# A change to a kernel

A Trainium2 kernel in Tile. Each change is traced through the code before it is run; then its result is given, and at the end why.

## The inputs

The reference program's inputs, by name, type and shape:

~~~text
x: float32 [64, 128, 160]
ctx_2048: float32 [64, 77, 256]
fside_S_0: float32 [128]
L0_xattn_to_q_w: float32 [160, 160]
L0_xattn_to_k_w: float32 [256, 160]
L0_xattn_to_v_w: float32 [256, 160]
L0_xattn_to_k_object_w: float32 [256, 160]
L0_xattn_to_v_object_w: float32 [256, 160]
L0_xattn_to_k_others_w: float32 [256, 160]
L0_xattn_to_v_others_w: float32 [256, 160]
L0_xattn_to_k_ip_w: float32 [256, 160]
L0_xattn_to_v_ip_w: float32 [256, 160]
L0_xattn_to_out_w: float32 [160, 160]
L0_xattn_to_out_b: float32 [160]
L1_xattn_Wq: float32 [160, 160]
L1_xattn_Wk: float32 [256, 160]
L1_xattn_Wv: float32 [256, 160]
L1_xattn_Wk_ip: float32 [256, 160]
L1_xattn_Wv_ip: float32 [256, 160]
L1_xattn_Wout: float32 [160, 160]
L1_xattn_bout: float32 [160]
L2_xattn_Wq: float32 [160, 160]
L2_xattn_Wk: float32 [160, 256]
L2_xattn_Wv: float32 [160, 256]
L2_xattn_Wk_ip: float32 [160, 256]
L2_xattn_Wv_ip: float32 [160, 256]
L2_xattn_Wo: float32 [160, 160]
L2_xattn_bo: float32 [160]
L3_xattn_W_q: float32 [160, 160]
L3_xattn_W_k: float32 [256, 160]
L3_xattn_W_v: float32 [256, 160]
L3_xattn_W_k_ip: float32 [256, 160]
L3_xattn_W_v_ip: float32 [256, 160]
L3_xattn_W_out: float32 [160, 160]
L3_xattn_b_out: float32 [160]
~~~

## The kernel

This version passes the check below. Parts that the changes do not touch are left out, as marked.

~~~python
import math
from contextlib import ExitStack
import numpy as np
import concourse.bass as bass
import concourse.tile as tile
from concourse import mybir
from concourse._compat import with_exitstack
F32 = mybir.dt.float32
F16 = mybir.dt.float16
AF = mybir.ActivationFunctionType
ALU = mybir.AluOpType
AX = mybir.AxisListType
PSUM = bass.MemoryType.PSUM
DRAM = bass.MemoryType.DRAM
H, D, C = 20, 8, 160
S, T, CE = 128, 77, 256
NIP, TT = 4, 73
NG, GH = 7, 3
GW = GH * T
SCALE = 1.0 / math.sqrt(D)
MROW = 96
KST = MROW + H
G = 4
NQ = G * S
TOK = G * T
PB = 2
PQ = PB * S
PT = PB * T
NSTR = (6, 4)
DT1 = {"load": 6.0, "x": 8.0, "q": 14.0, "A": 6.0, "m": 6.0, "B": 6.0, "n": 6.0}
DT2 = {"load": 6.0, "x": 8.0, "q": 14.0, "A": 6.0, "m": 6.0, "K": 8.0, "n": 10.0}
KVDT = 4.0
OFF = (24.0, 20.0)
def nheads(g):
    return min(GH, H - GH * g)
def tile_off(g, i):
    return 0 if i == 0 else nheads(g) * T - 128
def host_consts():
    kmask = np.zeros((72, GH), np.float32)
# ... lines 40 to 55 left out
    for g in range(NG):
        ty = 1 if g == NG - 1 else 0
        for i in range(2):
            for j in range(GH):
                jj = j if j < nheads(g) else 0
                vinit[:, g, i, 24 + j] = vmask[:, ty, i, jj * D]
    mv1 = np.zeros((128, H, 86), np.float16)
    mv1[:TT, :, 85] = 1.0
    vipm = np.zeros((80, H), np.float32)
    for n in range(NIP):
        for h in range(H):
            vipm[n * H + h, h] = 1.0
# ... lines 68 to 71 left out
def xattn_kernel(ctx: ExitStack, tc: tile.TileContext, a: dict, out: bass.AP, layers=(0, 1, 2, 3)):
    nc = tc.nc
    x, ctx_t = a["x"], a["ctx_2048"]
    B = x.shape[0]
    NGRP = B // G
    NBT = min(B, 32)
    NA = B // NBT
    pools = {}
    def pool(name, bufs=1, space=None):
        kw = {"space": space} if space is not None else {}
        return ctx.enter_context(tc.tile_pool(name=name, bufs=bufs, **kw))
    cst = pool("cst")
    dram = pool("dram", 1, DRAM)
    pool_ps = ctx.enter_context(ExitStack())
    psum = pool_ps.enter_context(tc.tile_pool(name="psum0", bufs=2, space=PSUM))
    psb = {"M": 2}
    pro = ctx.enter_context(ExitStack())
    w = pro.enter_context(tc.tile_pool(name="wpro", bufs=2))
    def ps(tag, shape, dt=F32, name="m"):
        return psum.tile(shape, dt, name="ps_" + name, tag=tag, bufs=psb[tag])
    def ct(name, shape, dt=F32):
        return cst.tile(shape, dt, name=name, tag=name)
# ... lines 94 to 108 left out
    def load_w(W, transposed):
        kin = W.shape[1] if transposed else W.shape[0]
        nch = (kin + 127) // 128
        dst = w.tile([128, 2, C], F32, name="wld", tag="wld")
# ... lines 113 to 117 left out
        src = w.tile([128, 2, CE], F32, name="wsrc", tag="wsrc", bufs=1)
# ... lines 119 to 122 left out
            p_ = ps("M", [128, C])
# ... lines 124 to 137 left out
    wvh = ct("wvh", [128, 2, 4 * C], F16)
    wvl = ct("wvl", [128, 2, 4 * C], F16)
    wo = ct("wo", [128, 3, 2, C])
    nc.gpsimd.memset(wo, 0.0)
    w3 = ct("w3", [128, C])
    w3r = ct("w3r", [128, G, C])
    nc.gpsimd.memset(w3r, 0.0)
    bias3 = ct("bias3", [S, C])
    def padq(t_, l, i, rows):
        return t_[rows, l, i, 0:192].rearrange("p (g r) -> p g r", r=32)[:, :, 0:24], t_[rows, l, i, 192:208]
    def gsplit(ap):
        return ap[:, 0:144].rearrange("p (g r) -> p g r", r=24), ap[:, 144:160]
    def load_rows(W, transposed, segs):
        dst = w.tile([128, C], F32, name="wrl", tag="wrl")
# ... lines 152 to 155 left out
        src = w.tile([128, 2, 128], F32, name="wrs", tag="wrs", bufs=1)
# ... lines 157 to 159 left out
        p_ = ps("M", [128, C])
# ... lines 161 to 164 left out
    for l in (3, 0, 1, 2):
        nq, nk, nv, no, nb, tr = names[l]
        full = slice(0, 128)
        for segs, his, los in (
# ... lines 169 to 172 left out
            th = w.tile([128, C], F16, name="wqt", tag="wqt")
# ... lines 174 to 185 left out
        for nm, hi, lo in ((nk, wkh, wkl), (nv, wvh, wvl)):
            dk = load_w(a[nm], tr)
            sl = slice(l * C, (l + 1) * C)
            nc.scalar.copy(hi[:, :, sl], dk)
            nc.vector.tensor_tensor(lo[:, :, sl], dk, hi[:, :, sl], ALU.subtract)
        if l == 3:
            nc.sync.dma_start(w3, a[no][0:128, :])
            for q_ in range(4):
                nc.sync.dma_start(w3r[32 * q_:32 * q_ + 32, q_, :], a[no][128:160, :])
            nc.sync.dma_start(bias3, a[nb].rearrange("(o c) -> o c", o=1).to_broadcast([S, C]))
        elif not tr:
            for g in range(NG):
                n = nheads(g) * D
                nc.sync.dma_start(wo[32 * (g % 4):32 * (g % 4) + n, l, g // 4, :], a[no][24 * g:24 * g + n, :])
            nc.sync.dma_start(wo[24:25, l, 0, :], a[nb].rearrange("(o c) -> o c", o=1))
        else:
            src = w.tile([128, 2, CE], F32, name="wsrc", tag="wsrc", bufs=1)
# ... lines 203 to 206 left out
                p_ = ps("M", [128, C])
# ... lines 208 to 212 left out
    kipd = [dram.tile([C + 8, B, NIP], F16, name=f"kipd{i}", tag=f"kipd{i}") for i in range(2)]
    vipd = dram.tile([NA, NIP, NBT, C], F32, name="vipd", tag="vipd")
    ipT = [w.tile([128, 2, NA, 128], F16, name=f"ipT{i}", bufs=1) for i in range(2)]
    if 3 in layers:
        wkip = load_w(a["L3_xattn_W_k_ip"], False)
        wvip = load_w(a["L3_xattn_W_v_ip"], False)
        wkiph = w.tile([128, 2, C], F16, name="wkiph", bufs=1)
        wkipl = w.tile([128, 2, C], F16, name="wkipl", bufs=1)
        wviph = w.tile([128, 2, C], F16, name="wviph", bufs=1)
        wvipl = w.tile([128, 2, C], F16, name="wvipl", bufs=1)
# ... lines 223 to 225 left out
        NT = NIP * NBT
# ... lines 227 to 229 left out
        for ai in range(NA):
            ip = w.tile([128, CE], F32, name="ip", bufs=1)
            for n in range(NIP):
                nc.sync.dma_start(ip[n * NBT:(n + 1) * NBT, :], ctx_t[ai * NBT:(ai + 1) * NBT, TT + n, :])
            sq = w.tile([128, CE], F32, name="ipsq", bufs=1)
            nc.vector.tensor_tensor(sq[:NT], ip[:NT], ip[:NT], ALU.mult)
            ss = w.tile([128, 1], F32, name="ipss", bufs=1)
# ... lines 237 to 241 left out
            rr = w.tile([128, 1], F32, name="iprr", bufs=1)
            nc.vector.reciprocal(rr[:NT], ss[:NT])
            ipn = w.tile([128, CE], F32, name="ipn", bufs=1)
            nc.vector.tensor_scalar(ipn[:NT], ip[:NT], rr[:NT], None, ALU.mult)
            for src_, dst_ in ((ip, ipT), (ipn, ipnT)):
                h_ = w.tile([128, 2, CE], F16, name="iphl", bufs=1)
# ... lines 248 to 250 left out
                    p_ = ps("M", [128, 2, 128], F16)
# ... lines 252 to 254 left out
        for m0, mn in ((0, 128), (128, 32)):
            p_ = ps("M", [128, NA, 128])
# ... lines 257 to 261 left out
            kh = w.tile([128, NA, NBT, NIP], F16, name="kiph", bufs=1)
            kl = w.tile([128, NA, NBT, NIP], F16, name="kipl", bufs=1)
# ... lines 264 to 272 left out
        for ai in range(NA):
            p_ = ps("M", [128, C])
# ... lines 275 to 279 left out
            vv = w.tile([128, C], F32, name="vipsb", bufs=1)
# ... lines 281 to 284 left out
    kds = [[dram.tile([4 * C + 8, TOK], F16, name=f"kd{i}_{k}", tag=f"kd{i}_{k}") for k in range(2)] for i in range(NGRP)]
    vds = [dram.tile([G, 2 * T, 4 * C], F32, name=f"vd{i}", tag=f"vd{i}") for i in range(NGRP)]
    gds = [dram.tile([TT, 2, TOK], F16, name=f"gd{i}", tag=f"gd{i}") for i in range(NGRP)]
    NP = B // PB
    xds = [dram.tile([S, PB, C], F32, name=f"xd{i}", tag=f"xd{i}") for i in range(NP)]
    class Ring:
        def __init__(self, name, n, shape, dt=F32, space=None):
            p_ = psum if space is not None else w
            self.t = [p_.tile(shape, dt, name=f"{name}{i}", tag=f"{name}{i}", bufs=1) for i in range(n)]
            self.k = 0
        def __call__(self):
            t_ = self.t[self.k % len(self.t)]
            self.k += 1
            return t_
    def do_kv(gi):
        kd, vd = kds[gi], vds[gi]
        b0 = gi * G
        cf = ctx_t[b0:b0 + G].rearrange("b t f -> (b t) f")
        cx = w.tile([128, 3, CE], F32, name="cx", bufs=1)
        nc.sync.dma_start(cx[:, 0:2, :], cf[0:256].rearrange("(k p) f -> p k f", p=128))
        nc.sync.dma_start(cx[:52, 2, :], cf[256:308])
        ch = w.tile([128, 2, 3, CE], F16, name="ch", bufs=1)
        cT = [w.tile([128, 2, TOK], F16, name=f"cT{i}", bufs=2) for i in range(2)]
# ... lines 308 to 312 left out
            p_ = ps("M", [128, 2, TOK], F16, name="cT")
# ... lines 314 to 318 left out
        for m in range(5):
            p_ = ps("M", [128, TOK], name="kp")
# ... lines 321 to 325 left out
            kh = w.tile([128, TOK], F16, name="kh")
            kl = w.tile([128, TOK], F16, name="kl")
# ... lines 328 to 331 left out
            if m == 4:
                nc.sync.dma_start(kd[0][640:648, :], kh[0:8])
                nc.sync.dma_start(kd[1][640:648, :], kl[0:8])
            yield "kv"
        for k_, n in ((0, 128), (1, 128), (2, 52)):
            vs = w.tile([128, 4 * C], F32, name="vs", bufs=2)
            for o0, on in ((0, 480), (480, 160)):
                p_ = ps("M", [128, 480], name="vp")
# ... lines 340 to 354 left out
        p_ = ps("M", [TT, G, T], name="gram")
        for b in range(G):
            for part in range(2):
                k_ = 0
                for c in range(2):
                    for i, j in ((0, 0), (0, 1), (1, 0)):
                        lh = cT[i][:, c, b * T:b * T + TT]
                        if part == 0:
                            nc.tensor.matmul(p_[:, b, 0:TT], lh, cT[j][:, c, b * T:b * T + TT], start=(k_ == 0), stop=(k_ == 5))
                        else:
                            rh = ipnT[j][:, c, ai, :NIP * NBT].rearrange("p (n b) -> p n b", b=NBT)[:, :, bb + b]
                            nc.tensor.matmul(p_[:, b, TT:T], lh, rh, start=(k_ == 0), stop=(k_ == 5))
                        k_ += 1
        gg = w.tile([TT, 2, TOK], F16, name="gg", bufs=1)
        nc.scalar.copy(gg[:, 0], p_.rearrange("p b t -> p (b t)"))
        nc.vector.tensor_tensor(gg[:, 1], p_.rearrange("p b t -> p (b t)"), gg[:, 0], ALU.subtract)
        nc.sync.dma_start(gds[gi], gg)
        yield "kv"
    def load_kblk(st, pi, l):
        gi, hf = divmod(pi, G // PB)
        kd, kb = kds[gi], kblks[st]
        nt = T if l < 3 else TT
        kc = kcs()
        for sl_, i in ((0, 0), (1, 1), (2, 0)):
            nc.sync.dma_start(kc[24 * sl_:24 * sl_ + 24], kd[i][l * C:l * C + 168, hf * PT:(hf + 1) * PT].rearrange("(g r) t -> r g t", r=24))
        if l == 3:
            ki = w.tile([72, NG, PB, NIP], F16, name="ki", tag=f"ki{st}", bufs=1)
            for sl_, i in ((0, 0), (1, 1), (2, 0)):
                nc.sync.dma_start(ki[24 * sl_:24 * sl_ + 24], kipd[i].rearrange("(g r) b n -> r g b n", r=24)[:, :, pi * PB:pi * PB + PB, :])
        kcv = kc.rearrange("p g (b t) -> p b g t", b=PB)
        for j in range(GH):
            ng = NG if j < 2 else NG - 1
            m_ = kmask[0:72, j:j + 1]
            nc.vector.tensor_scalar(kb[0:72, :, 0:ng, j * T:j * T + nt], kcv[:, :, 0:ng, 0:nt], m_, None, ALU.mult)
            if l == 3:
                nc.vector.tensor_scalar(kb[0:72, :, 0:ng, j * T + TT:(j + 1) * T], ki[:, 0:ng].rearrange("p g b n -> p b g n"), m_, None, ALU.mult)
        return kb
    def load_vblk(st, pi, l):
        gi, hf = divmod(pi, G // PB)
        vb = vblks[st]
        for i in range(2):
            vf = vfs()
            nc.sync.dma_start(vf, vds[gi][hf * PB:(hf + 1) * PB, 26 * i:26 * i + 128, l * C:(l + 1) * C].rearrange("b p c -> p b c"))
            for b in range(PB):
                nc.gpsimd.tensor_tensor(
                    vb[:, b, 0:6, i, 0:24], vf[:, b, 0:144].rearrange("p (g r) -> p g r", r=24),
                    vmask[:, 0:1, i, :].to_broadcast([128, 6, 24]), ALU.mult)
            nc.gpsimd.tensor_tensor(vb[:, :, 6, i, 0:16], vf[:, :, 144:160], vmask[:, 1:2, i, 0:16].to_broadcast([128, PB, 16]), ALU.mult)
        return vb
    def do_q(st, xs, l):
        xhl = w.tile([128, PB, 384], F16, name="xhl", tag=f"xhl{st}", bufs=1)
        xT = w.tile([128, 3, PQ], F16, name="xT", tag=f"xT{st}", bufs=1)
        nc.scalar.copy(xhl[:, :, 160:320], xs)
        nc.vector.tensor_copy(xhl[:, :, 320:384], xs[:, :, 96:160])
        nc.gpsimd.tensor_tensor(xhl[:, :, 0:160], xs, xhl[:, :, 160:320], ALU.subtract)
        pA_ = ps("M", [128, 3, PQ], F16, name="xT")
        for i in (2, 1, 0):
            for b in range(PB):
                nc.tensor.transpose(pA_[:, i, b * S:(b + 1) * S], xhl[:, b, i * 128:(i + 1) * 128], ident16)
        nc.scalar.copy(xT, pA_)
        yield "x"
        qs = qss[st]
        qhl = w.tile([128, 2, 2, PQ], F16, name="qhl", tag=f"qhl{st}", bufs=1)
        pq = ps("M", [128, 2, PQ], name="q")
        for hf in range(2):
            for k_, (i, sl_) in enumerate(((3, 2), (1, 1), (2, 1), (0, 0))):
                nc.tensor.matmul(pq[:, hf], wq[:, l, i, hf * 128:(hf + 1) * 128], xT[:, sl_, :], start=(k_ == 0), stop=(k_ == 3))
        nc.scalar.copy(qhl[:, 0], pq)
        nc.vector.tensor_tensor(qhl[:, 1], pq, qhl[:, 0], ALU.subtract)
        qd = dram.tile([2, 2 * 128, PQ], F16, name="qd", tag=f"qd{st}", bufs=1)
        nc.sync.dma_start(qd.rearrange("t (f p) n -> p (t f) n", p=128), qhl.rearrange("p t f n -> p (t f) n"))
        for slot, t_ in ((0, 0), (1, 0), (2, 1)):
            nc.sync.dma_start(qs[24 * slot:24 * slot + 24], qd[t_].rearrange("(g r) n -> r g n", r=32)[0:24, 0:NG])
        yield "q"
    def do_max(st, qs, kb, l, ipS=None):
        nt = T if l < 3 else TT
        m16 = w.tile([128, PB, H], F16, name="m16", tag=f"m16{st}", bufs=1)
        for b in range(PB):
            for i in range(4):
                gs = range(2 * i, min(NG, 2 * i + 2))
                nh = sum(nheads(g) for g in gs)
                pa = ps("A", [128, 2 * GW], name="A")
                for k_, g in enumerate(gs):
                    wd = nheads(g) * T
                    nc.tensor.matmul(pa[:, k_ * GW:k_ * GW + wd], qs[0:96, g, b * S:(b + 1) * S], kb[0:96, b, g, 0:wd], start=True, stop=True)
                v = pa[:, 0:nh * T].rearrange("p (h t) -> p h t", t=T)
                nc.vector.tensor_reduce(m16[:, b, 6 * i:6 * i + nh], v[:, :, 0:nt], AX.X, ALU.max)
                if ipS is not None:
                    nc.scalar.copy(ipS[:, b, :, 6 * i:6 * i + nh].rearrange("p n h -> p h n"), v[:, :, TT:T])
            yield "A"
        pm = ps("M", [H, PB, S], F16, name="mT")
        for k_ in range(PB):
            nc.tensor.transpose(pm[:, k_, :], m16[:, k_, :], ident16)
        mT = w.tile([H, PB * S], F16, name="mT", tag=f"mT{st}", bufs=1)
        nc.scalar.copy(mT, pm.rearrange("p b s -> p (b s)"))
        nc.sync.dma_start(qs[MROW:KST], mT[:, None, :].to_broadcast([H, NG, PB * S]))
        yield "m"
    def do_layer(st, pi, l, xs):
        kb = load_kblk(st, pi, l)
        vb = load_vblk(st, pi, l)
        yield "load"
        yield from do_q(st, xs, l)
        qs = qss[st]
        yield from do_max(st, qs, kb, l)
        pv = pvs()
        for b in range(PB):
            for hf in range(2):
                gs = list(range(4 * hf, min(NG, 4 * hf + 4)))
                for i in range(2):
                    pb = pbs()
                    for k_, g in enumerate(gs):
                        o = tile_off(g, i)
                        nc.tensor.matmul(pb[:, k_, :], kb[0:KST, b, g, o:o + 128], qs[0:KST, g, b * S:(b + 1) * S], start=True, stop=True)
                    P = Ps()
                    nc.scalar.activation(P[:, 0:len(gs)], pb[:, 0:len(gs)], AF.Exp, scale=SCALE)
                    for k_, g in enumerate(gs):
                        c0 = 32 * (g % 4)
                        nc.tensor.matmul(pv[c0:c0 + 27, b, hf, :], vb[:, b, g, i, 0:27], P[:, k_, :], start=(i == 0), stop=(i == 1))
            yield "B"
        t1, at = t1s(), ats()
        rd = w.tile([128, 16, 3], F32, name="rd", tag=f"rd{st}", bufs=1)
        nc.vector.transpose(t1, pv.rearrange("p b h s -> p (b h s)"))
        tv = t1.rearrange("p (k r) -> p k r", r=32)
        nc.vector.reciprocal(rd, tv[:, :, 24:27])
        tn_ = tv[:, :, 0:24].rearrange("p k (j d) -> p k j d", d=D)
        nc.gpsimd.tensor_tensor(tn_, tn_, rd[:, :, :, None].to_broadcast([128, 16, 3, D]), ALU.mult)
        nc.vector.tensor_copy(tv[:, :, 24:25], one16)
        nc.vector.transpose(at.rearrange("p b h s -> p (b h s)"), t1)
        po = ps("M", [128, PB, C], name="out")
        for k_ in range(PB):
            nc.tensor.matmul(po[:, k_, :], at[:, k_, 0, :], wo[:, l, 0, :], start=True, stop=False)
            nc.tensor.matmul(po[:, k_, :], at[0:96, k_, 1, :], wo[0:96, l, 1, :], start=False, stop=True)
        nc.vector.tensor_tensor(xs, po, xs, ALU.add)
        yield "n"
    def do_layer3(st, pi, xs):
        gi, hf = divmod(pi, G // PB)
        b0 = pi * PB
        ai, bb = divmod(b0, NBT)
        hb = slice(hf * PB, (hf + 1) * PB)
        kb = load_kblk(st, pi, 3)
        v3 = w.tile([TT, PB, C], F32, name="v3", tag=f"v3{st}", bufs=1)
        nc.sync.dma_start(v3, vds[gi][hb, 0:TT, 3 * C:4 * C].rearrange("b t c -> t b c"))
        vip = w.tile([80, PB, C], F32, name="vip", tag=f"vip{st}", bufs=1)
        gg = w.tile([TT, 2, PT], F16, name="gg", tag=f"gg{st}", bufs=1)
        nc.sync.dma_start(gg, gds[gi][:, :, hf * PT:(hf + 1) * PT])
        gh, gl = (gg[:, i].rearrange("p (b t) -> p b t", b=PB) for i in range(2))
        for n in range(NIP):
            srcd = vipd[ai, n, bb:bb + PB, :]
            nc.sync.dma_start(vip[n * H:(n + 1) * H], srcd[None].to_broadcast([H, PB, C]))
        for b in range(PB):
            vv = vip[:, b].rearrange("p (h d) -> p h d", d=D)
            nc.gpsimd.tensor_tensor(vv, vv, vipm[:, :, None].to_broadcast([80, H, D]), ALU.mult)
        ipS = w.tile([128, PB, NIP, H], F32, name="ipS", tag=f"ipS{st}", bufs=1)
        yield "load"
        yield from do_q(st, xs, 3)
        qs = qss[st]
        yield from do_max(st, qs, kb, 3, ipS)
        sm = w.tile([128, PB, H, 13], F32, name="sm", tag=f"sm{st}", bufs=1)
        nsq = w.tile([128, PB, H], F32, name="nsq", tag=f"nsq{st}", bufs=1)
        nc.gpsimd.tensor_tensor(xs, xs, bias3[:, None, :].to_broadcast([S, PB, C]), ALU.add)
        for b in range(PB):
            mh, ml = mvs()
            nc.vector.tensor_copy(mh[0:TT, :, 0:T], gh[:, b:b + 1, :].to_broadcast([TT, H, T]))
            nc.vector.tensor_copy(ml[0:TT, :, 0:T], gl[:, b:b + 1, :].to_broadcast([TT, H, T]))
            vv = v3[:, b].rearrange("p (h d) -> p h d", d=D)
            nc.gpsimd.tensor_copy(mh[0:TT, :, 77:85], vv)
            nc.gpsimd.tensor_tensor(ml[0:TT, :, 77:85], vv, mh[0:TT, :, 77:85], ALU.subtract)
            ph, pl = phl()
            PA = PAs()
            for i in range(4):
                gs = range(2 * i, min(NG, 2 * i + 2))
                nh = sum(nheads(g) for g in gs)
                pa = xps()
                for k_, g in enumerate(gs):
                    wd = nheads(g) * T
                    nc.tensor.matmul(pa[:, k_ * GW:k_ * GW + wd], qs[0:KST, g, b * S:(b + 1) * S], kb[0:KST, b, g, 0:wd], start=True, stop=True)
                v = pa[:, 0:nh * T].rearrange("p (h t) -> p h t", t=T)
                nc.scalar.activation(PA[:, 6 * i:6 * i + nh, :], v[:, :, 0:TT], AF.Exp, scale=SCALE)
            yield "K"
            for i in range(5):
                pb = xps()[0:TT].rearrange("p (k s) -> p k s", s=S)
                for k_ in range(4):
                    g, j = divmod(4 * i + k_, GH)
                    nc.tensor.matmul(pb[:, k_, :], kb[0:KST, b, g, j * T:j * T + TT], qs[0:KST, g, b * S:(b + 1) * S], start=True, stop=True)
                P = P3s()
                nc.scalar.activation(P, pb, AF.Exp, scale=SCALE)
                hsl = slice(4 * i, 4 * i + 4)
                nc.scalar.copy(ph[0:TT, hsl], P)
                nc.gpsimd.tensor_tensor(pl[0:TT, hsl], P, ph[0:TT, hsl], ALU.subtract)
            yield "K"
            for i in range(4):
                pk = xps()[:, 0:430].rearrange("p (k t) -> p k t", t=86)
                for k_ in range(5):
                    h = 5 * i + k_
                    nc.tensor.matmul(pk[:, k_, :], ph[:, h, :], mh[:, h, :], start=True, stop=False)
                    nc.tensor.matmul(pk[:, k_, :], ph[:, h, :], ml[:, h, :], start=False, stop=False)
                    nc.tensor.matmul(pk[:, k_, :], pl[:, h, :], mh[:, h, :], start=False, stop=True)
                hsl = slice(5 * i, 5 * i + 5)
                tmp = tmps()
                for k_ in range(5):
                    h = 5 * i + k_
                    nc.vector.scalar_tensor_tensor(tmp, pk[:, k_, 0:TT], 1.0, PA[:, h, :], ALU.mult, ALU.mult, accum_out=nsq[:, b, h:h + 1])
                nc.scalar.copy(sm[:, b, hsl, :], pk[:, :, TT:86])
            yield "K"
        den = sm[:, :, :, 12]
        nrm = w.tile([128, PB, H], F32, name="nrm", tag=f"nrm{st}", bufs=1)
        nc.vector.tensor_scalar(nsq, nsq, 1e-30, None, ALU.max)
        nc.scalar.activation(nrm, nsq, AF.Ln)
        nc.scalar.activation(nrm, nrm, AF.Exp, scale=0.5)
        nc.vector.scalar_tensor_tensor(nrm, den, 1e-12, nrm, ALU.mult, ALU.max)
        r2 = w.tile([128, PB, H], F32, name="r2", tag=f"r2{st}", bufs=1)
        nc.vector.reciprocal(r2, nrm)
        u = w.tile([128, PB, NIP, H], F32, name="u", tag=f"u{st}", bufs=1)
        mx = w.tile([128, PB, H], F32, name="mx", tag=f"mx{st}", bufs=1)
        uh = u.rearrange("p b n h -> p b h n")
        nc.vector.tensor_tensor(uh, sm[:, :, :, 0:4], r2[:, :, :, None].to_broadcast([128, PB, H, NIP]), ALU.mult)
        nc.vector.scalar_tensor_tensor(u, ipS, 2.0 * SCALE, u, ALU.mult, ALU.add)
        nc.vector.tensor_reduce(mx, uh, AX.X, ALU.max)
        nc.vector.tensor_tensor(u, u, mx[:, :, None, :].to_broadcast([128, PB, NIP, H]), ALU.subtract)
        nc.scalar.activation(u, u, AF.Exp, scale=0.5)
        sm2 = w.tile([128, PB, H], F32, name="sm2", tag=f"sm2{st}", bufs=1)
        nc.vector.tensor_reduce(sm2, uh, AX.X, ALU.add)
        rs = w.tile([128, PB, H], F32, name="rs", tag=f"rs{st}", bufs=1)
        nc.vector.reciprocal(rs, sm2)
        nc.vector.tensor_scalar(rs, rs, fmask, None, ALU.mult)
        rdn = w.tile([128, PB, H], F32, name="rdn", tag=f"rdn{st}", bufs=1)
        nc.vector.reciprocal(rdn, den)
        tn = w.tile([128, PB, H, D], F32, name="tn", tag=f"tn{st}", bufs=1)
        nc.vector.tensor_tensor(u, u, rs[:, :, None, :].to_broadcast([128, PB, NIP, H]), ALU.mult)
        nc.vector.tensor_tensor(tn, sm[:, :, :, 4:12], rdn[:, :, :, None].to_broadcast([128, PB, H, D]), ALU.mult)
        yield "n"
        pp = ps("M", [80, PB, S], name="pT")
        for b in range(PB):
            nc.tensor.transpose(pp[:, b, :], u[:, b].rearrange("p n h -> p (n h)"), ident)
        pT = w.tile([80, PB, S], F32, name="pT", tag=f"pT{st}", bufs=1)
        nc.scalar.copy(pT, pp)
        t0 = ps("M", [128, PB, S], name="t0")
        for b in range(PB):
            tb = tn[:, b].rearrange("p h d -> p (h d)")
            nc.tensor.matmul(t0[:, b, :], tb[:, 0:128], ident, start=True, stop=False)
            nc.tensor.matmul(t0[:, b, :], vip[:, b, 0:128], pT[:, b, :], start=False, stop=True)
        at0 = w.tile([128, PB, S], F32, name="at0", tag=f"at0{st}", bufs=1)
        nc.scalar.copy(at0, t0)
        t1 = ps("M", [32 * PB, S], name="t1")
        for b in range(PB):
            tb = tn[:, b].rearrange("p h d -> p (h d)")
            nc.tensor.matmul(t1[32 * b:32 * b + 32, :], tb[:, 128:160], ident, start=True, stop=False)
        for b in range(PB):
            nc.tensor.matmul(t1[32 * b:32 * b + 32, :], vip[:, b, 128:160], pT[:, b, :], start=False, stop=True)
        at1 = w.tile([32 * PB, S], F32, name="at1", tag=f"at1{st}", bufs=1)
        nc.vector.tensor_copy(at1, t1)
        yield "n"
        po = ps("M", [128, PB, C], name="out")
        for k_ in range(PB):
            nc.tensor.matmul(po[:, k_, :], at0[:, k_, :], w3, start=True, stop=False)
            nc.tensor.matmul(po[:, k_, :], at1, w3r[0:32 * PB, k_, :], start=False, stop=True)
        nc.vector.tensor_tensor(xs, po, xs, ALU.add)
        nc.sync.dma_start(out[b0:b0 + PB].rearrange("b s c -> s b c"), xs)
        yield "n"
    def run(gens, dts):
        live = [[t0_, k_, g_] for k_, (t0_, g_) in enumerate(gens)]
        while live:
            e = min(live, key=lambda r_: (r_[0], r_[1]))
            try:
                e[0] += dts[next(e[2])]
            except StopIteration:
                live.remove(e)
    def const_tiles(n, with_v):
        for i in range(n):
            kb = w.tile([128, PB, NG, GW], F16, name=f"kb{i}", bufs=1)
            for b in range(PB):
                (nc.gpsimd if b % 2 else nc.vector).memset(kb[:, b], 0.0)
                nc.sync.dma_start(kb[MROW:KST, b], a["c_kind"])
            kblks.append(kb)
            q_ = w.tile([128, NG, PQ], F16, name=f"qs{i}", bufs=1)
            nc.gpsimd.memset(q_, 0.0)
            qss.append(q_)
            if with_v:
                vb = w.tile([128, PB, NG, 2, 32], F32, name=f"vb{i}", bufs=1)
                for b in range(PB):
                    nc.sync.dma_start(vb[:, b].rearrange("p a b c -> p (a b c)"), a["c_vinit"])
                vblks.append(vb)
    kblks, vblks, qss = [], [], []
    with ExitStack() as p1:
        w = p1.enter_context(tc.tile_pool(name="w1", bufs=2))
        psum = p1.enter_context(tc.tile_pool(name="psum1", bufs=2, space=PSUM))
        psb = {"A": 2, "M": 2}
        NS = min(NSTR[0], NP)
        const_tiles(NS, True)
        pvs = Ring("pv", 2, [128, PB, 2, S], space=PSUM)
        pbs = Ring("pb", 2, [128, 4, S], space=PSUM)
        for p_ in pvs.t:
            nc.vector.memset(p_, 1.0)
        Ps = Ring("P", 4, [128, 4, S])
        t1s = Ring("t1", 2, [128, 512])
        ats = Ring("at", 2, [128, PB, 2, S])
        kcs = Ring("kc", 2, [72, NG, PT], F16)
        vfs = Ring("vf", 2, [128, PB, C])
        todo = list(range(NP))
        def kv_all():
            for gi in range(NGRP):
                yield from do_kv(gi)
        def stream1(st):
            while todo:
                pi = todo.pop(0)
                xs = w.tile([128, PB, C], F32, name="xs", tag=f"xs{st}", bufs=2)
                nc.sync.dma_start(xs, x[pi * PB:(pi + 1) * PB].rearrange("b s c -> s b c"))
                for l in layers:
                    if l < 3:
                        yield from do_layer(st, pi, l, xs)
                if 3 in layers:
                    nc.sync.dma_start(xds[pi], xs)
                else:
                    nc.sync.dma_start(out[pi * PB:(pi + 1) * PB].rearrange("b s c -> s b c"), xs)
        run([(-20.0 * KVDT, kv_all())] + [(OFF[0] * st, stream1(st)) for st in range(NS)], dict(DT1, kv=KVDT))
    kblks, qss = [], []
    with ExitStack() as p2:
        w = p2.enter_context(tc.tile_pool(name="w2", bufs=2))
        psum = p2.enter_context(tc.tile_pool(name="psum2", bufs=2, space=PSUM))
        psb = {"A": 2, "M": 3}
        NS2 = min(NSTR[1], NP) if 3 in layers else 0
        const_tiles(NS2, False)
        xps = Ring("xp", 3, [128, 512], space=PSUM)
        P3s = Ring("P3", 2, [TT, 4, S])
        PAs = Ring("PA", 2, [128, H, TT])
        tmps = Ring("tmp", 2, [128, TT], F16)
        kcs = Ring("kc", 2, [72, NG, PT], F16)
        phs, pls = Ring("ph", 2, [128, H, S], F16), Ring("pl", 2, [128, H, S], F16)
        mhs, mls = Ring("mh", 2, [128, H, 86], F16), Ring("ml", 2, [128, H, 86], F16)
        for i in range(2):
            nc.gpsimd.memset(phs.t[i], 0.0)
            nc.gpsimd.memset(pls.t[i], 0.0)
            nc.sync.dma_start(mhs.t[i].rearrange("p a b -> p (a b)"), a["c_mv1"])
            nc.gpsimd.memset(mls.t[i], 0.0)
        phl = lambda: (phs(), pls())
        mvs = lambda: (mhs(), mls())
        todo = list(range(NP)) if NS2 else []
        def stream2(st):
            while todo:
                pi = todo.pop(0)
                xs = w.tile([128, PB, C], F32, name="xs", tag=f"xs{st}", bufs=2)
                nc.sync.dma_start(xs, xds[pi])
                yield from do_layer3(st, pi, xs)
        run([(OFF[1] * st, stream2(st)) for st in range(NS2)], DT2)
_INS = ["x", "ctx_2048", "fside_S_0",
# ... lines 700 to 703 left out
def kernel(**inputs):
# ... lines 705 to 710 left out
    for name, v in feed.items():
        arrays[f"in_{name}"] = v
        args[name] = nc.dram_tensor(f"in_{name}", v.shape, mybir.dt.from_np(v.dtype), kind="ExternalInput").ap()
    o = nc.dram_tensor("out_0", tuple(feed["x"].shape), F32, kind="ExternalOutput").ap()
# ... lines 715 to 719 left out
~~~

## The check

Each version is built for the chip and then run in the instruction-level simulator with its race detector on. The run must end, and the outputs must be finite and agree with the reference within bounds. A version can fail by a data race, a semaphore race, a deadlock, NaN or inf, wrong values, a read of memory that it has not written, or a refusal by the build. The simulator fills memory that was never written with NaN and refuses most reads of bytes that still belong to an earlier tile. Tile gives a tile its slot at its first write; tiles of one tag take their slots in the order in which the code first writes them, while other ready work may be reordered; a deadlock over slots is found when the kernel is built.

## Change 1, to the kernel above

~~~diff
--- before.py
+++ after.py
@@ -26,11 +26,10 @@
 PB = 2
 PQ = PB * S
 PT = PB * T
-NSTR = (6, 4)
-DT1 = {"load": 6.0, "x": 8.0, "q": 14.0, "A": 6.0, "m": 6.0, "B": 6.0, "n": 6.0}
-DT2 = {"load": 6.0, "x": 8.0, "q": 14.0, "A": 6.0, "m": 6.0, "K": 8.0, "n": 10.0}
-KVDT = 4.0
-OFF = (24.0, 20.0)
+NSTR = 5
+DT = {"load": 6.0, "x": 8.0, "q": 14.0, "A": 6.0, "m": 6.0, "B": 1.5, "n": 6.0, "K1": 1.5, "K3": 1.5, "w": 0.5, "t": 10.0, "kv": 4.0}
+OFF = 24.0
+NBUF = {"P": 3, "t1": 2, "at": 2, "kc": 2, "vf": 2, "xhl": 2, "sm": 1}
 def nheads(g):
     return min(GH, H - GH * g)
 def tile_off(g, i):
@@ -59,7 +58,7 @@
             for j in range(GH):
                 jj = j if j < nheads(g) else 0
                 vinit[:, g, i, 24 + j] = vmask[:, ty, i, jj * D]
-    mv1 = np.zeros((128, H, 86), np.float16)
+    mv1 = np.zeros((128, H, 86), np.float32)
     mv1[:TT, :, 85] = 1.0
     vipm = np.zeros((80, H), np.float32)
     for n in range(NIP):
@@ -140,7 +139,7 @@
     wo = ct("wo", [128, 3, 2, C])
     nc.gpsimd.memset(wo, 0.0)
     w3 = ct("w3", [128, C])
-    w3r = ct("w3r", [128, G, C])
+    w3r = ct("w3r", [32 * PB, PB, C])
     nc.gpsimd.memset(w3r, 0.0)
     bias3 = ct("bias3", [S, C])
     def padq(t_, l, i, rows):
@@ -190,7 +189,7 @@
             nc.vector.tensor_tensor(lo[:, :, sl], dk, hi[:, :, sl], ALU.subtract)
         if l == 3:
             nc.sync.dma_start(w3, a[no][0:128, :])
-            for q_ in range(4):
+            for q_ in range(PB):
                 nc.sync.dma_start(w3r[32 * q_:32 * q_ + 32, q_, :], a[no][128:160, :])
             nc.sync.dma_start(bias3, a[nb].rearrange("(o c) -> o c", o=1).to_broadcast([S, C]))
         elif not tr:
@@ -284,9 +283,8 @@
     pool_ps.close()
     kds = [[dram.tile([4 * C + 8, TOK], F16, name=f"kd{i}_{k}", tag=f"kd{i}_{k}") for k in range(2)] for i in range(NGRP)]
     vds = [dram.tile([G, 2 * T, 4 * C], F32, name=f"vd{i}", tag=f"vd{i}") for i in range(NGRP)]
-    gds = [dram.tile([TT, 2, TOK], F16, name=f"gd{i}", tag=f"gd{i}") for i in range(NGRP)]
+    gds = [dram.tile([TT, TOK], F32, name=f"gd{i}", tag=f"gd{i}") for i in range(NGRP)]
     NP = B // PB
-    xds = [dram.tile([S, PB, C], F32, name=f"xd{i}", tag=f"xd{i}") for i in range(NP)]
     class Ring:
         def __init__(self, name, n, shape, dt=F32, space=None):
             p_ = psum if space is not None else w
@@ -296,6 +294,13 @@
             t_ = self.t[self.k % len(self.t)]
             self.k += 1
             return t_
+    free = {"L3": NBUF["sm"], "K": 1, "pv": 2}
+    def take(what):
+        while free[what] == 0:
+            yield "w"
+        free[what] -= 1
+    def give(what):
+        free[what] += 1
     def do_kv(gi):
         kd, vd = kds[gi], vds[gi]
         b0 = gi * G
@@ -334,7 +339,7 @@
                 nc.sync.dma_start(kd[1][640:648, :], kl[0:8])
             yield "kv"
         for k_, n in ((0, 128), (1, 128), (2, 52)):
-            vs = w.tile([128, 4 * C], F32, name="vs", bufs=2)
+            vs = w.tile([128, 4 * C], F32, name="vs", bufs=1)
             for o0, on in ((0, 480), (480, 160)):
                 p_ = ps("M", [128, 480], name="vp")
                 i = 0
@@ -365,9 +370,8 @@
                             rh = ipnT[j][:, c, ai, :NIP * NBT].rearrange("p (n b) -> p n b", b=NBT)[:, :, bb + b]
                             nc.tensor.matmul(p_[:, b, TT:T], lh, rh, start=(k_ == 0), stop=(k_ == 5))
                         k_ += 1
-        gg = w.tile([TT, 2, TOK], F16, name="gg", bufs=1)
-        nc.scalar.copy(gg[:, 0], p_.rearrange("p b t -> p (b t)"))
-        nc.vector.tensor_tensor(gg[:, 1], p_.rearrange("p b t -> p (b t)"), gg[:, 0], ALU.subtract)
+        gg = w.tile([TT, TOK], F32, name="gk", bufs=1)
+        nc.scalar.copy(gg, p_.rearrange("p b t -> p (b t)"))
         nc.sync.dma_start(gds[gi], gg)
         yield "kv"
     def load_kblk(st, pi, l):
@@ -402,7 +406,7 @@
             nc.gpsimd.tensor_tensor(vb[:, :, 6, i, 0:16], vf[:, :, 144:160], vmask[:, 1:2, i, 0:16].to_broadcast([128, PB, 16]), ALU.mult)
         return vb
     def do_q(st, xs, l):
-        xhl = w.tile([128, PB, 384], F16, name="xhl", tag=f"xhl{st}", bufs=1)
+        xhl = xhls()
         xT = w.tile([128, 3, PQ], F16, name="xT", tag=f"xT{st}", bufs=1)
         nc.scalar.copy(xhl[:, :, 160:320], xs)
         nc.vector.tensor_copy(xhl[:, :, 320:384], xs[:, :, 96:160])
@@ -456,12 +460,13 @@
         yield from do_q(st, xs, l)
         qs = qss[st]
         yield from do_max(st, qs, kb, l)
+        yield from take("pv")
         pv = pvs()
         for b in range(PB):
             for hf in range(2):
                 gs = list(range(4 * hf, min(NG, 4 * hf + 4)))
                 for i in range(2):
-                    pb = pbs()
+                    pb = pbs().rearrange("p (k s) -> p k s", s=S)
                     for k_, g in enumerate(gs):
                         o = tile_off(g, i)
                         nc.tensor.matmul(pb[:, k_, :], kb[0:KST, b, g, o:o + 128], qs[0:KST, g, b * S:(b + 1) * S], start=True, stop=True)
@@ -470,7 +475,8 @@
                     for k_, g in enumerate(gs):
                         c0 = 32 * (g % 4)
                         nc.tensor.matmul(pv[c0:c0 + 27, b, hf, :], vb[:, b, g, i, 0:27], P[:, k_, :], start=(i == 0), stop=(i == 1))
-            yield "B"
+                    yield "B"
+        give("pv")
         t1, at = t1s(), ats()
         rd = w.tile([128, 16, 3], F32, name="rd", tag=f"rd{st}", bufs=1)
         nc.vector.transpose(t1, pv.rearrange("p b h s -> p (b h s)"))
@@ -491,13 +497,11 @@
         b0 = pi * PB
         ai, bb = divmod(b0, NBT)
         hb = slice(hf * PB, (hf + 1) * PB)
+        yield from take("L3")
         kb = load_kblk(st, pi, 3)
-        v3 = w.tile([TT, PB, C], F32, name="v3", tag=f"v3{st}", bufs=1)
+        v3, vip, gg = v3s(), vips(), ggs()
         nc.sync.dma_start(v3, vds[gi][hb, 0:TT, 3 * C:4 * C].rearrange("b t c -> t b c"))
-        vip = w.tile([80, PB, C], F32, name="vip", tag=f"vip{st}", bufs=1)
-        gg = w.tile([TT, 2, PT], F16, name="gg", tag=f"gg{st}", bufs=1)
-        nc.sync.dma_start(gg, gds[gi][:, :, hf * PT:(hf + 1) * PT])
-        gh, gl = (gg[:, i].rearrange("p (b t) -> p b t", b=PB) for i in range(2))
+        nc.sync.dma_start(gg, gds[gi][:, hf * PT:(hf + 1) * PT])
         for n in range(NIP):
             srcd = vipd[ai, n, bb:bb + PB, :]
             nc.sync.dma_start(vip[n * H:(n + 1) * H], srcd[None].to_broadcast([H, PB, C]))
@@ -509,91 +513,76 @@
         yield from do_q(st, xs, 3)
         qs = qss[st]
         yield from do_max(st, qs, kb, 3, ipS)
-        sm = w.tile([128, PB, H, 13], F32, name="sm", tag=f"sm{st}", bufs=1)
-        nsq = w.tile([128, PB, H], F32, name="nsq", tag=f"nsq{st}", bufs=1)
+        sm, nsq = sms(), nsqs()
         nc.gpsimd.tensor_tensor(xs, xs, bias3[:, None, :].to_broadcast([S, PB, C]), ALU.add)
         for b in range(PB):
-            mh, ml = mvs()
-            nc.vector.tensor_copy(mh[0:TT, :, 0:T], gh[:, b:b + 1, :].to_broadcast([TT, H, T]))
-            nc.vector.tensor_copy(ml[0:TT, :, 0:T], gl[:, b:b + 1, :].to_broadcast([TT, H, T]))
-            vv = v3[:, b].rearrange("p (h d) -> p h d", d=D)
-            nc.gpsimd.tensor_copy(mh[0:TT, :, 77:85], vv)
-            nc.gpsimd.tensor_tensor(ml[0:TT, :, 77:85], vv, mh[0:TT, :, 77:85], ALU.subtract)
-            ph, pl = phl()
-            PA = PAs()
+            yield from take("K")
+            mv, PA = mvs(), PAs()
+            nc.vector.tensor_copy(mv[0:TT, :, 0:T], gg[:, b * T:(b + 1) * T][:, None, :].to_broadcast([TT, H, T]))
+            nc.gpsimd.tensor_copy(mv[0:TT, :, 77:85], v3[:, b].rearrange("p (h d) -> p h d", d=D))
             for i in range(4):
                 gs = range(2 * i, min(NG, 2 * i + 2))
                 nh = sum(nheads(g) for g in gs)
-                pa = xps()
+                pa = pbs()
                 for k_, g in enumerate(gs):
                     wd = nheads(g) * T
                     nc.tensor.matmul(pa[:, k_ * GW:k_ * GW + wd], qs[0:KST, g, b * S:(b + 1) * S], kb[0:KST, b, g, 0:wd], start=True, stop=True)
                 v = pa[:, 0:nh * T].rearrange("p (h t) -> p h t", t=T)
                 nc.scalar.activation(PA[:, 6 * i:6 * i + nh, :], v[:, :, 0:TT], AF.Exp, scale=SCALE)
-            yield "K"
+                yield "K1"
+            P = P3s()
             for i in range(5):
-                pb = xps()[0:TT].rearrange("p (k s) -> p k s", s=S)
+                pb = pbs()[0:TT].rearrange("p (k s) -> p k s", s=S)
                 for k_ in range(4):
                     g, j = divmod(4 * i + k_, GH)
                     nc.tensor.matmul(pb[:, k_, :], kb[0:KST, b, g, j * T:j * T + TT], qs[0:KST, g, b * S:(b + 1) * S], start=True, stop=True)
-                P = P3s()
-                nc.scalar.activation(P, pb, AF.Exp, scale=SCALE)
-                hsl = slice(4 * i, 4 * i + 4)
-                nc.scalar.copy(ph[0:TT, hsl], P)
-                nc.gpsimd.tensor_tensor(pl[0:TT, hsl], P, ph[0:TT, hsl], ALU.subtract)
-            yield "K"
+                nc.scalar.activation(P[0:TT, 4 * i:4 * i + 4], pb, AF.Exp, scale=SCALE)
+                yield "K1"
             for i in range(4):
-                pk = xps()[:, 0:430].rearrange("p (k t) -> p k t", t=86)
+                pk = pbs()[:, 0:430].rearrange("p (k t) -> p k t", t=86)
                 for k_ in range(5):
                     h = 5 * i + k_
-                    nc.tensor.matmul(pk[:, k_, :], ph[:, h, :], mh[:, h, :], start=True, stop=False)
-                    nc.tensor.matmul(pk[:, k_, :], ph[:, h, :], ml[:, h, :], start=False, stop=False)
-                    nc.tensor.matmul(pk[:, k_, :], pl[:, h, :], mh[:, h, :], start=False, stop=True)
+                    nc.tensor.matmul(pk[:, k_, :], P[:, h, :], mv[:, h, :], start=True, stop=True)
                 hsl = slice(5 * i, 5 * i + 5)
                 tmp = tmps()
                 for k_ in range(5):
                     h = 5 * i + k_
                     nc.vector.scalar_tensor_tensor(tmp, pk[:, k_, 0:TT], 1.0, PA[:, h, :], ALU.mult, ALU.mult, accum_out=nsq[:, b, h:h + 1])
                 nc.scalar.copy(sm[:, b, hsl, :], pk[:, :, TT:86])
-            yield "K"
+                if i == 3:
+                    give("K")
+                yield "K3"
         den = sm[:, :, :, 12]
-        nrm = w.tile([128, PB, H], F32, name="nrm", tag=f"nrm{st}", bufs=1)
+        nrm, r2, u, mx, sm2, rs, rdn, tn = nrms(), r2s(), us(), mxs(), sm2s(), rss(), rdns(), tns()
         nc.vector.tensor_scalar(nsq, nsq, 1e-30, None, ALU.max)
         nc.scalar.activation(nrm, nsq, AF.Ln)
         nc.scalar.activation(nrm, nrm, AF.Exp, scale=0.5)
         nc.vector.scalar_tensor_tensor(nrm, den, 1e-12, nrm, ALU.mult, ALU.max)
-        r2 = w.tile([128, PB, H], F32, name="r2", tag=f"r2{st}", bufs=1)
         nc.vector.reciprocal(r2, nrm)
-        u = w.tile([128, PB, NIP, H], F32, name="u", tag=f"u{st}", bufs=1)
-        mx = w.tile([128, PB, H], F32, name="mx", tag=f"mx{st}", bufs=1)
         uh = u.rearrange("p b n h -> p b h n")
         nc.vector.tensor_tensor(uh, sm[:, :, :, 0:4], r2[:, :, :, None].to_broadcast([128, PB, H, NIP]), ALU.mult)
         nc.vector.scalar_tensor_tensor(u, ipS, 2.0 * SCALE, u, ALU.mult, ALU.add)
         nc.vector.tensor_reduce(mx, uh, AX.X, ALU.max)
         nc.vector.tensor_tensor(u, u, mx[:, :, None, :].to_broadcast([128, PB, NIP, H]), ALU.subtract)
         nc.scalar.activation(u, u, AF.Exp, scale=0.5)
-        sm2 = w.tile([128, PB, H], F32, name="sm2", tag=f"sm2{st}", bufs=1)
         nc.vector.tensor_reduce(sm2, uh, AX.X, ALU.add)
-        rs = w.tile([128, PB, H], F32, name="rs", tag=f"rs{st}", bufs=1)
         nc.vector.reciprocal(rs, sm2)
         nc.vector.tensor_scalar(rs, rs, fmask, None, ALU.mult)
-        rdn = w.tile([128, PB, H], F32, name="rdn", tag=f"rdn{st}", bufs=1)
         nc.vector.reciprocal(rdn, den)
-        tn = w.tile([128, PB, H, D], F32, name="tn", tag=f"tn{st}", bufs=1)
         nc.vector.tensor_tensor(u, u, rs[:, :, None, :].to_broadcast([128, PB, NIP, H]), ALU.mult)
         nc.vector.tensor_tensor(tn, sm[:, :, :, 4:12], rdn[:, :, :, None].to_broadcast([128, PB, H, D]), ALU.mult)
-        yield "n"
+        yield "t"
         pp = ps("M", [80, PB, S], name="pT")
         for b in range(PB):
             nc.tensor.transpose(pp[:, b, :], u[:, b].rearrange("p n h -> p (n h)"), ident)
-        pT = w.tile([80, PB, S], F32, name="pT", tag=f"pT{st}", bufs=1)
+        pT = w.tile([80, PB, S], F32, name="pT", tag=f"qhl{st}", bufs=1)
         nc.scalar.copy(pT, pp)
         t0 = ps("M", [128, PB, S], name="t0")
         for b in range(PB):
             tb = tn[:, b].rearrange("p h d -> p (h d)")
             nc.tensor.matmul(t0[:, b, :], tb[:, 0:128], ident, start=True, stop=False)
             nc.tensor.matmul(t0[:, b, :], vip[:, b, 0:128], pT[:, b, :], start=False, stop=True)
-        at0 = w.tile([128, PB, S], F32, name="at0", tag=f"at0{st}", bufs=1)
+        at0 = w.tile([128, PB, S], F32, name="at0", tag=f"xT{st}", bufs=1)
         nc.scalar.copy(at0, t0)
         t1 = ps("M", [32 * PB, S], name="t1")
         for b in range(PB):
@@ -601,16 +590,15 @@
             nc.tensor.matmul(t1[32 * b:32 * b + 32, :], tb[:, 128:160], ident, start=True, stop=False)
         for b in range(PB):
             nc.tensor.matmul(t1[32 * b:32 * b + 32, :], vip[:, b, 128:160], pT[:, b, :], start=False, stop=True)
-        at1 = w.tile([32 * PB, S], F32, name="at1", tag=f"at1{st}", bufs=1)
+        at1 = w.tile([32 * PB, S], F32, name="at1", tag=f"mT{st}", bufs=1)
         nc.vector.tensor_copy(at1, t1)
-        yield "n"
         po = ps("M", [128, PB, C], name="out")
         for k_ in range(PB):
             nc.tensor.matmul(po[:, k_, :], at0[:, k_, :], w3, start=True, stop=False)
-            nc.tensor.matmul(po[:, k_, :], at1, w3r[0:32 * PB, k_, :], start=False, stop=True)
+            nc.tensor.matmul(po[:, k_, :], at1, w3r[:, k_, :], start=False, stop=True)
         nc.vector.tensor_tensor(xs, po, xs, ALU.add)
-        nc.sync.dma_start(out[b0:b0 + PB].rearrange("b s c -> s b c"), xs)
-        yield "n"
+        give("L3")
+        yield "t"
     def run(gens, dts):
         live = [[t0_, k_, g_] for k_, (t0_, g_) in enumerate(gens)]
         while live:
@@ -619,83 +607,67 @@
                 e[0] += dts[next(e[2])]
             except StopIteration:
                 live.remove(e)
-    def const_tiles(n, with_v):
-        for i in range(n):
-            kb = w.tile([128, PB, NG, GW], F16, name=f"kb{i}", bufs=1)
-            for b in range(PB):
-                (nc.gpsimd if b % 2 else nc.vector).memset(kb[:, b], 0.0)
-                nc.sync.dma_start(kb[MROW:KST, b], a["c_kind"])
-            kblks.append(kb)
-            q_ = w.tile([128, NG, PQ], F16, name=f"qs{i}", bufs=1)
-            nc.gpsimd.memset(q_, 0.0)
-            qss.append(q_)
-            if with_v:
-                vb = w.tile([128, PB, NG, 2, 32], F32, name=f"vb{i}", bufs=1)
-                for b in range(PB):
-                    nc.sync.dma_start(vb[:, b].rearrange("p a b c -> p (a b c)"), a["c_vinit"])
-                vblks.append(vb)
+    w = pool("w1", 2)
+    psum = pool("psum1", 2, PSUM)
+    psb = {"A": 2, "M": 2}
+    NS = min(NSTR, NP)
     kblks, vblks, qss = [], [], []
-    with ExitStack() as p1:
-        w = p1.enter_context(tc.tile_pool(name="w1", bufs=2))
-        psum = p1.enter_context(tc.tile_pool(name="psum1", bufs=2, space=PSUM))
-        psb = {"A": 2, "M": 2}
-        NS = min(NSTR[0], NP)
-        const_tiles(NS, True)
-        pvs = Ring("pv", 2, [128, PB, 2, S], space=PSUM)
-        pbs = Ring("pb", 2, [128, 4, S], space=PSUM)
-        for p_ in pvs.t:
-            nc.vector.memset(p_, 1.0)
-        Ps = Ring("P", 4, [128, 4, S])
-        t1s = Ring("t1", 2, [128, 512])
-        ats = Ring("at", 2, [128, PB, 2, S])
-        kcs = Ring("kc", 2, [72, NG, PT], F16)
-        vfs = Ring("vf", 2, [128, PB, C])
-        todo = list(range(NP))
-        def kv_all():
-            for gi in range(NGRP):
-                yield from do_kv(gi)
-        def stream1(st):
-            while todo:
-                pi = todo.pop(0)
-                xs = w.tile([128, PB, C], F32, name="xs", tag=f"xs{st}", bufs=2)
-                nc.sync.dma_start(xs, x[pi * PB:(pi + 1) * PB].rearrange("b s c -> s b c"))
-                for l in layers:
-                    if l < 3:
-                        yield from do_layer(st, pi, l, xs)
-                if 3 in layers:
-                    nc.sync.dma_start(xds[pi], xs)
+    for i in range(NS):
+        kb = w.tile([128, PB, NG, GW], F16, name=f"kb{i}", bufs=1)
+        for b in range(PB):
+            (nc.gpsimd if b % 2 else nc.vector).memset(kb[:, b], 0.0)
+            nc.sync.dma_start(kb[MROW:KST, b], a["c_kind"])
+        kblks.append(kb)
+        q_ = w.tile([128, NG, PQ], F16, name=f"qs{i}", bufs=1)
+        nc.gpsimd.memset(q_, 0.0)
+        qss.append(q_)
+        vb = w.tile([128, PB, NG, 2, 32], F32, name=f"vb{i}", bufs=1)
+        for b in range(PB):
+            nc.sync.dma_start(vb[:, b].rearrange("p a b c -> p (a b c)"), a["c_vinit"])
+        vblks.append(vb)
+    pvs = Ring("pv", 2, [128, PB, 2, S], space=PSUM)
+    pbs = Ring("pb", 2, [128, 512], space=PSUM)
+    for p_ in pvs.t:
+        nc.vector.memset(p_, 1.0)
+    Ps = Ring("P", NBUF["P"], [128, 4, S])
+    t1s = Ring("t1", NBUF["t1"], [128, 512])
+    ats = Ring("at", NBUF["at"], [128, PB, 2, S])
+    kcs = Ring("kc", NBUF["kc"], [72, NG, PT], F16)
+    vfs = Ring("vf", NBUF["vf"], [128, PB, C])
+    xhls = Ring("xhl", NBUF["xhl"], [128, PB, 384], F16)
+    if 3 in layers:
+        P3s = Ring("P3", 1, [128, H, S])
+        PAs = Ring("PA", 1, [128, H, TT])
+        mvs = Ring("mv", 1, [128, H, 86])
+        tmps = Ring("tmp", 2, [128, TT], F16)
+        nsm = NBUF["sm"]
+        v3s = Ring("v3", nsm, [TT, PB, C])
+        vips = Ring("vip", nsm, [80, PB, C])
+        ggs = Ring("gg", nsm, [TT, PT])
+        sms = Ring("sm", nsm, [128, PB, H, 13])
+        us = Ring("u", nsm, [128, PB, NIP, H])
+        tns = Ring("tn", nsm, [128, PB, H, D])
+        nsqs, nrms, r2s, mxs, sm2s, rss, rdns = (Ring(n_, nsm, [128, PB, H]) for n_ in ("nsq", "nrm", "r2", "mx", "sm2", "rs", "rdn"))
+        for t_ in P3s.t:
+            nc.gpsimd.memset(t_, 0.0)
+        for t_ in mvs.t:
+            nc.sync.dma_start(t_.rearrange("p a b -> p (a b)"), a["c_mv1"])
+    todo = list(range(NP))
+    def kv_all():
+        for gi in range(NGRP):
+            yield from do_kv(gi)
+    def stream(st):
+        while todo:
+            pi = todo.pop(0)
+            xs = w.tile([128, PB, C], F32, name="xs", tag=f"xs{st}", bufs=2)
+            nc.sync.dma_start(xs, x[pi * PB:(pi + 1) * PB].rearrange("b s c -> s b c"))
+            for l in layers:
+                if l < 3:
+                    yield from do_layer(st, pi, l, xs)
                 else:
-                    nc.sync.dma_start(out[pi * PB:(pi + 1) * PB].rearrange("b s c -> s b c"), xs)
-        run([(-20.0 * KVDT, kv_all())] + [(OFF[0] * st, stream1(st)) for st in range(NS)], dict(DT1, kv=KVDT))
-    kblks, qss = [], []
-    with ExitStack() as p2:
-        w = p2.enter_context(tc.tile_pool(name="w2", bufs=2))
-        psum = p2.enter_context(tc.tile_pool(name="psum2", bufs=2, space=PSUM))
-        psb = {"A": 2, "M": 3}
-        NS2 = min(NSTR[1], NP) if 3 in layers else 0
-        const_tiles(NS2, False)
-        xps = Ring("xp", 3, [128, 512], space=PSUM)
-        P3s = Ring("P3", 2, [TT, 4, S])
-        PAs = Ring("PA", 2, [128, H, TT])
-        tmps = Ring("tmp", 2, [128, TT], F16)
-        kcs = Ring("kc", 2, [72, NG, PT], F16)
-        phs, pls = Ring("ph", 2, [128, H, S], F16), Ring("pl", 2, [128, H, S], F16)
-        mhs, mls = Ring("mh", 2, [128, H, 86], F16), Ring("ml", 2, [128, H, 86], F16)
-        for i in range(2):
-            nc.gpsimd.memset(phs.t[i], 0.0)
-            nc.gpsimd.memset(pls.t[i], 0.0)
-            nc.sync.dma_start(mhs.t[i].rearrange("p a b -> p (a b)"), a["c_mv1"])
-            nc.gpsimd.memset(mls.t[i], 0.0)
-        phl = lambda: (phs(), pls())
-        mvs = lambda: (mhs(), mls())
-        todo = list(range(NP)) if NS2 else []
-        def stream2(st):
-            while todo:
-                pi = todo.pop(0)
-                xs = w.tile([128, PB, C], F32, name="xs", tag=f"xs{st}", bufs=2)
-                nc.sync.dma_start(xs, xds[pi])
-                yield from do_layer3(st, pi, xs)
-        run([(OFF[1] * st, stream2(st)) for st in range(NS2)], DT2)
+                    yield from do_layer3(st, pi, xs)
+            nc.sync.dma_start(out[pi * PB:(pi + 1) * PB].rearrange("b s c -> s b c"), xs)
+    run([(-20.0 * DT["kv"], kv_all())] + [(OFF * st, stream(st)) for st in range(NS)], DT)
 _INS = ["x", "ctx_2048", "fside_S_0",
         "L0_xattn_to_q_w", "L0_xattn_to_k_w", "L0_xattn_to_v_w", "L0_xattn_to_out_w", "L0_xattn_to_out_b",
         "L1_xattn_Wq", "L1_xattn_Wk", "L1_xattn_Wv", "L1_xattn_Wout", "L1_xattn_bout",
~~~

### Trace

**Step 1. Hunks in order.**
- Constants: `NSTR = 5`, one `DT`, `OFF = 24.0`, `NBUF`.
- `mv1` becomes float32.
- `w3r` shrinks to [64, 2, 160], loaded for `q_` 0 and 1.
- `gds` becomes one fp32 plane. `xds` goes.
- `take`/`give` are new: emission-time counters for "L3", "K" and "pv".
- `vs` drops to 1 buffer. `gg` in `do_kv` becomes fp32 under the name "gk".
- `xhl` comes from a two-tile ring shared by all streams.
- `do_layer`: `take("pv")`, `pbs()` rearranged, a yield after every `i`.
- `do_layer3`: rings for all working tiles, fp32 `P` and `mv`, PSUM from `pbs`; `pT`, `at0`, `at1` take the tags `qhl`, `xT`, `mT`.
- The two phases merge into one pool pair and one `run`.

**Step 2. Can a ring hand out a `pv` that another stream still holds?** `pvs` is round-robin over 2 tiles, while `free["pv"]` only counts. A late holder finishing first would break it. After `take`, every holder makes 8 yields (2 × 2 × 2) of 1.5, so `give` runs 12.0 after `take`. `run` picks the smallest (time, index). Two takes ordered by that key give in the same order 12.0 later, and every increment is a multiple of 0.5, hence exact. Example: stream 0 takes at t=46 and gives at 58; stream 1 takes at 50 and gives at 62. A third taker finds `while free[what] == 0` until 58, then receives tile 0, which is the freed one. After `give`, the `nc.vector.transpose(t1, pv...)` that reads `pv` is emitted before any yield, so the next holder's writes come later in code and are ordered as WAR. The suspicion fails.

**Step 3. Accumulation in `pv` across the new yield.** `start=(i == 0)` opens rows c0..c0+26 of column block (b, hf), and the yield follows before `i == 1`. TensorE's start flag clears written-bits for the whole bank on that quadrant, per the Trainium skill's PSUM page. Between the two `i` trips no other group opens in the same bank and quadrant: groups of one `hf` have distinct c0 (0, 32, 64, 96), and other streams hold the other bank. The sum survives. Rows outside the 27, and quadrant 3 of `hf` 1, keep the `memset(p_, 1.0)`, so the full transpose reads written data.

**Step 4. Other shared rings.** `xhls()`: the three writes cover columns 0:160, 160:320, 320:384, and the transposes precede `yield "x"`, so no other stream enters in between. `pbs()`: each of the four uses is written and drained before its yield. `Ps()`, `t1s()`, `ats()`, `kcs()` and `vfs()` have no yield between first write and last read either. `P3s`, `PAs` and `mvs` have one tile and live across K1 and K3 yields; `take("K")` guards them. `give("K")` comes after the last `nc.scalar.copy(sm...)`, with no later read of `P`, `mv` or `PA` in that trip.

**Step 5. The "L3" single tiles.** `v3`, `vip`, `gg`, `sm`, `nsq` and `u` through `tn` are taken after `take("L3")`, whose count is 1. `give("L3")` follows the final add into `xs`. Does anything spin for ever? A waiter adds 0.5 per "w" and the holder eventually has the smallest time. A holder of L3 waits only for K, which is free because only an L3 holder uses it. A `pv` holder waits for nothing. Emission ends.

**Step 6. Tag sharing and slot cycles.** `pT` (1024 B) uses the `qhl{st}` slot (2048 B). `qhl` is last read by the DMA to `qd`, ahead of `qs`, the scores and `u`; `pT` is written after `u`, so the wait points backwards. `at0` follows `xT`, last read by the q matmuls. `at1` [64, 128] fp32 is 512 B, as is `mT`; `mT` ends at the DMA into `qs[MROW:KST]`. In the next layer `qhl`, `xT` and `mT` wait for matmuls already emitted. For M (2 slots): `pp`, `t0`, `t1`, `po` run in order, each evacuated before the second next needs its slot. No M tile stays live across a yield. No cycle arises.

**Step 7. PSUM space.** A 2 × 1848 B, M 2 × at most 2048 B, `pv` 2 × 2048 B, `pb` 2 × 2048 B: eight banks. The old pool is closed by `pool_ps.close()`.

**Step 8. SBUF space, in bytes per partition, rounded to 32.** kb 6496×5 = 32480; qs 17920; vb 17920; P 6144; t1 and at 8192; kc 4352; vf 2560; xhl 3072; P3 10240; PA 5856; mv 6880; tmp 320; L3 rings 1280+1280+640+2080+640+1280+1120 = 8320. do_kv: cx 3072, ch 3072, cT 4992, kh/kl 2560, vs 2560, gk 1248 = 17504. Per stream: xT 1536, qhl 2048, m16 96, mT 512, rd 192, ki 128, ipS 640, xs 2560 = 7712, ×5 = 38560. Sum 180320.

Constants: wq about 8192, four k/v weights 10240, wo 3840, w3 640, w3r 1280, bias3 640, identities and masks about 1400, giving about 26.2 KB, plus `ipnT` at 1024 per NA. Several of those declarations are left out. Around 207.6 KB for NA=1 against about 208 KiB. The passing first phase, counted the same way, comes to 176224 plus constants 1280 larger, so growth is about 2.8 KB. It fits for a small NA; the margin is narrow and not fully provable.

**Step 9. Numerics and initial contents.** `P` rows 73..127 are zeroed by `memset(t_, 0.0)` and only [0:TT] is rewritten. `mv` rows 73..127 and column 85 come from `c_mv1`, now float32 and DMAed into a float32 tile. Columns 0:77 come from `gg`, 77:85 from `v3`. One fp32 matmul replaces the three hi/lo products, so accuracy is not worse. The inputs of `pk` match in dtype, with 430 columns in a bank. GpSimd touches only SBUF in the new lines. The stt reads one PSUM input.

**Step 10. `kb` and `qs` reused between layer kinds.** For l<3, `kb` columns j*T..j*T+76 are written whole; for l=3, 73 from `kc` and 4 from `ki`. The missing head of group 6 stays at the memset zero. `qs` rows 0:72 and 96:104 are rewritten per layer. `vb` is untouched in layer 3.

**Step 11. Emission order of kv against readers.** `kv_all` starts at -80 with 4.0 per yield; 11 yields per group (part of them left out) gives group 2 by about 52, while pair 4 starts at 96. Later pairs come slower than before, because layer 3 is in the same stream. Writes to `gds`, `kds` and `vds` precede the reads.

**Step 12. Names and keys.** Every yielded key is in `DT`. Ring tags such as "P30", "sm20", "r20" do not meet "P0", "sm0". Ring tags "at0" and "at1" differ from the tags of the layer 3 tiles of those names. `w3r[:, k_, :]` has 64 rows, as `at1` does.

**Step 13. Weighing.** No fault was found on the printed lines. The riskiest access is the `pv` hand-out, closed by the equal eight-step tenure after `yield from take("pv")`. What remains is SBUF room, where some constants are unseen. The forecast is a pass, with a build refusal for space as the main alternative.

Verdict before the run: it passes the check (chance of passing: 82 in 100).

### Result

The version passed the check.

## Why change 1 passed

A near version was refused by the build:

~~~text
ValueError: Not enough space for pool "w1" with 184.21875 kb per partition, max_allocated=0 in MemoryType.SB. There was 180.25 kb per partition left
  Pool allocated at kernel.py:81
  line 674, in kernel: xattn_kernel(tc, args, o)
~~~

From that version to this one:

~~~diff
--- before.py
+++ after.py
@@ -28,7 +28,7 @@
 PT = PB * T
 NSTR = 5
-DT = {"load": 6.0, "x": 8.0, "q": 14.0, "A": 6.0, "m": 6.0, "B": 1.5, "n": 6.0, "K1": 1.5, "K3": 1.5, "t": 10.0, "kv": 4.0}
+DT = {"load": 6.0, "x": 8.0, "q": 14.0, "A": 6.0, "m": 6.0, "B": 1.5, "n": 6.0, "K1": 1.5, "K3": 1.5, "w": 0.5, "t": 10.0, "kv": 4.0}
 OFF = 24.0
-NBUF = {"P": 3, "t1": 2, "at": 2, "kc": 2, "vf": 2, "xhl": 2, "sm": 2}
+NBUF = {"P": 3, "t1": 2, "at": 2, "kc": 2, "vf": 2, "xhl": 2, "sm": 1}
 def nheads(g):
     return min(GH, H - GH * g)
@@ -295,4 +295,11 @@
             self.k += 1
             return t_
+    free = {"L3": NBUF["sm"], "K": 1, "pv": 2}
+    def take(what):
+        while free[what] == 0:
+            yield "w"
+        free[what] -= 1
+    def give(what):
+        free[what] += 1
     def do_kv(gi):
         kd, vd = kds[gi], vds[gi]
@@ -454,4 +461,5 @@
         qs = qss[st]
         yield from do_max(st, qs, kb, l)
+        yield from take("pv")
         pv = pvs()
         for b in range(PB):
@@ -469,4 +477,5 @@
                         nc.tensor.matmul(pv[c0:c0 + 27, b, hf, :], vb[:, b, g, i, 0:27], P[:, k_, :], start=(i == 0), stop=(i == 1))
                     yield "B"
+        give("pv")
         t1, at = t1s(), ats()
         rd = w.tile([128, 16, 3], F32, name="rd", tag=f"rd{st}", bufs=1)
@@ -489,4 +498,5 @@
         ai, bb = divmod(b0, NBT)
         hb = slice(hf * PB, (hf + 1) * PB)
+        yield from take("L3")
         kb = load_kblk(st, pi, 3)
         v3, vip, gg = v3s(), vips(), ggs()
@@ -507,4 +517,5 @@
         nc.gpsimd.tensor_tensor(xs, xs, bias3[:, None, :].to_broadcast([S, PB, C]), ALU.add)
         for b in range(PB):
+            yield from take("K")
             mv, PA = mvs(), PAs()
             nc.vector.tensor_copy(mv[0:TT, :, 0:T], gg[:, b * T:(b + 1) * T][:, None, :].to_broadcast([TT, H, T]))
@@ -539,4 +550,6 @@
                     nc.vector.scalar_tensor_tensor(tmp, pk[:, k_, 0:TT], 1.0, PA[:, h, :], ALU.mult, ALU.mult, accum_out=nsq[:, b, h:h + 1])
                 nc.scalar.copy(sm[:, b, hsl, :], pk[:, :, TT:86])
+                if i == 3:
+                    give("K")
                 yield "K3"
         den = sm[:, :, :, 12]
@@ -585,4 +598,5 @@
             nc.tensor.matmul(po[:, k_, :], at1, w3r[:, k_, :], start=False, stop=True)
         nc.vector.tensor_tensor(xs, po, xs, ALU.add)
+        give("L3")
         yield "t"
     def run(gens, dts):
~~~

The tightest place is room in pool "w1". The message gives the deciding rule: the pool must fit in the 180.25 kb per partition left.

The near version asked for 184.21875 kb with `"sm": 2`, so it missed by 3.96875 kb. `NBUF` sizes the layer 3 rings from `v3s` to `rdns` through `nsm = NBUF["sm"]`. One set of them, padded to 32 bytes, is 1280 + 1280 + 640 + 2080 + 640 + 1280 + 1120 = 8320 B, or 8.125 kb. With `"sm": 1` the pool needs 176.09375 kb, and 4.15625 kb stay free.

Single buffers raise a second risk: five streams now share one `sm`, `u`, `tn` and the rest, across yields. `free = {"L3": NBUF["sm"], "K": 1, "pv": 2}` with `yield from take("L3")` admits one stream, and `give("L3")` is reached only after the add into `xs` has been emitted. The next holder's writes therefore come later in the code than the last reads, and Tile orders them. A waiter moves on by `"w": 0.5`, so the emission loop ends. The near version lacked these counters too, but the build stopped it on space. What two streams sharing one set without `take` would do is not run.

On a chip. No chip run of this version is shown, and a pass in the simulator leaves that open.

The trace in hindsight. The forecast was right. Step 8 decided it: its 180320 B is 176.09375 kb, exactly the near version's figure less 8.125 kb. The result settles its open doubt about the constants, whose total rested on left-out declarations: 4.15625 kb were spare.

Step 2 is false in "stream 1 takes at 50": it starts at `OFF` = 24 and takes at 24 + 46 = 70. The equal tenure of 12.0 still holds.

Step 1 is too broad in "rings for all working tiles": `ipS` keeps its own `w.tile` under the tag `ipS{st}`, and step 8 counts it per stream.

Step 10 is false in "96:104": `KST` is 96 + 20, so rows 96 to 115 are rewritten.

Step 11's yields per group lean on left-out lines of `do_kv`. Step 9's claim that accuracy is not worse was a guess, and the check's bounds were met.

To carry over. When a change merges two phases into one pool and shares single buffers between streams, add the pool up in bytes against the room left, and check that each shared buffer's holder is emitted through its last read before the next one enters.
